# A change to a kernel

A Trainium2 kernel in Tile for eight cores. Each change is traced through the code before it is run; then its result is given, and at the end why.

## The inputs

From the reference program:

~~~python
kernel_name = 'mk_xattn_ffn_d1_seqx_r8_160c64'
~~~

The reference program's inputs, by name, type and shape, before any split over the cores:

~~~text
x: bfloat16 [4, 256, 256]
ctx_1024: bfloat16 [4, 256, 128]
L0_xattn_Wq: bfloat16 [128, 128]
L0_xattn_bq: bfloat16 [128]
L0_xattn_Wk: bfloat16 [128, 128]
L0_xattn_bk: bfloat16 [128]
L0_ffn_gate_w: bfloat16 [8, 256]
L0_ffn_w_gate: bfloat16 [8, 128, 256]
L0_ffn_w_up: bfloat16 [8, 128, 256]
L0_ffn_w_down: bfloat16 [8, 256, 128]
L0_ffn_sh_gate: bfloat16 [256, 256]
L0_ffn_sh_up: bfloat16 [256, 256]
L0_ffn_sh_down: bfloat16 [256, 256]
L0_ffn_se_gate_w: bfloat16 [1, 256]
~~~

## The kernel

This version passes the check below.

~~~python
import ml_dtypes
import numpy as np
import concourse.bass as bass
import concourse.tile as tile
from concourse import mybir
from concourse.libnrt import PhysicalAddress, get_dma_mask_from_physical, logical_to_physical_core_id
F32 = mybir.dt.float32
BF16 = mybir.dt.bfloat16
FP16 = mybir.dt.float16
ALU = mybir.AluOpType
ACTF = mybir.ActivationFunctionType
AX = mybir.AxisListType
ENG = mybir.EngineType
EPS = 1e-5
N_RANKS = 8
GROUPS = ((1, 2), (4, 5), (3, 6), (7,))
R8 = ("core_a", "core_b", "hbm")
def input_shard_spec():
    return {
        "x": (("core_a", "core_b"), "hbm", None),
        "ctx_1024": (("core_a", "core_b"), None, None),
        "L0_ffn_w_gate": (R8, None, None),
        "L0_ffn_w_up": (R8, None, None),
        "L0_ffn_w_down": (R8, None, None),
        "L0_ffn_sh_gate": (R8, None),
        "L0_ffn_sh_up": (R8, None),
        "L0_ffn_sh_down": (R8, None),
    }
def rank_phys(arm, r):
    return logical_to_physical_core_id(arm.logical - arm.logical % 8 + r)
def kernel(tc, ins, outs):
    nc = tc.nc
    with (
        tc.sbuf_pool(name="sb", bufs=1) as sb,
        tc.psum_pool(name="ps", bufs=1) as psp,
        tc.manual_schedule(),
    ):
        body(tc, nc, sb, psp, ins, outs[0])
def split_bf16(v):
    hi = float(np.float32(v).astype(ml_dtypes.bfloat16))
    lo = float(np.float32(v - hi).astype(ml_dtypes.bfloat16))
    return hi, lo
def body(tc, nc, sb, psp, ins, out):
    def sbt(name, shape, dt=BF16):
        return sb.tile(shape, dt, name=name, tag=name)
    def pst(bank, shape, dt=F32):
        return psp.tile(shape, dt, name=f"ps{bank}", tag=f"ps{bank}")
    PE, V, A, G, S = nc.tensor, nc.vector, nc.scalar, nc.gpsimd, nc.sync
    mm = PE.matmul
    wq_sb = sbt("wq_sb", [128, 128])
    wk_sb = sbt("wk_sb", [128, 128])
    ctx_sb = sbt("ctx_sb", [128, 2, 128])
    x_sb = sbt("x_sb", [128, 256])
    wg_sb = sbt("wg_sb", [128, 256])
    wu_sb = sbt("wu_sb", [128, 256])
    wd_sb = sbt("wd_sb", [128, 2, 128])
    ws_sb = sbt("ws_sb", [96, 256])
    bq_sb = sbt("bq_sb", [128, 1])
    gw_sb = sbt("gw_sb", [9, 256])
    S.dma_start(out=wq_sb[:], in_=ins["L0_xattn_Wq"][:])
    S.dma_start(out=wk_sb[:], in_=ins["L0_xattn_Wk"][:])
    S.dma_start(out=wg_sb[:], in_=ins["L0_ffn_w_gate"][:].rearrange("e h c -> (e h) c"))
    S.dma_start(out=x_sb[:], in_=ins["x"][:].rearrange("b l d -> (b l) d"))
    S.dma_start(out=wu_sb[:], in_=ins["L0_ffn_w_up"][:].rearrange("e h c -> (e h) c"))
    S.dma_start(out=gw_sb[0:8, :], in_=ins["L0_ffn_gate_w"][:])
    S.dma_start(out=wd_sb[:], in_=ins["L0_ffn_w_down"][:].rearrange("e (j p) h -> p (e j) h", p=128))
    A.preload_act_table(ACTF.Exp)
    ident = sbt("ident", [128, 128])
    junk = sbt("junk", [128, 128])
    jmat = sbt("jmat", [128, 2, 258])
    mhalf = sbt("mhalf", [128, 1], F32)
    mask = sbt("mask", [128, 9], F32)
    epsc = sbt("epsc", [128, 2])
    e_hi, e_lo = split_bf16((256 * EPS) ** 0.5)
    V.memset(ident[:], 0.0)
    V.memset(jmat[:], -1.0 / 256)
    V.memset(jmat[:, :, 256:257], 1.0 / 256)
    V.memset(junk[:], 0.0)
    V.memset(mhalf[:], -0.5)
    V.memset(mask[:, 8:9], 1.0)
    V.memset(epsc[:, 0:1], e_hi)
    V.memset(epsc[:, 1:2], e_lo)
    G.dma_start(out=ctx_sb[:], in_=ins["ctx_1024"][:].rearrange("b (p j) c -> p (b j) c", j=2))
    G.dma_start(out=bq_sb[:], in_=ins["L0_xattn_bq"][:].unsqueeze(1))
    G.affine_select(
        out=ident[:], in_=ident[:], compare_op=ALU.not_equal, fill=1.0, base=0,
        pattern=[[-1, 128]], channel_multiplier=1,
    )
    G.dma_start(out=ws_sb[0:32, :], in_=ins["L0_ffn_sh_gate"][:])
    G.dma_start(out=ws_sb[32:64, :], in_=ins["L0_ffn_sh_up"][:])
    G.dma_start(out=ws_sb[64:96, :], in_=ins["L0_ffn_sh_down"][:])
    G.dma_start(out=gw_sb[8:9, :], in_=ins["L0_ffn_se_gate_w"][:])
    for k in range(2):
        G.affine_select(
            out=jmat[:, k, 0:256], in_=jmat[:, k, 0:256], compare_op=ALU.not_equal,
            fill=1.0 - 1.0 / 256, base=k, pattern=[[-1, 256]], channel_multiplier=2,
        )
    mg = sbt("mg", [128, 2, 128])
    mu = sbt("mu", [128, 2, 128])
    ms = sbt("ms", [128, 2, 96])
    md = sbt("md", [128, 2, 128])
    wgT = sbt("wgT", [128, 8, 2, 128])
    wuT = sbt("wuT", [128, 8, 2, 128])
    wsT = sbt("wsT", [128, 8, 2, 96])
    wdT = sbt("wdT", [128, 8, 2, 128])
    every = sbt("every", [128, N_RANKS, 256])
    mine = sbt("mine", [128, 256])
    def flat(t):
        return t[:].rearrange("p r a b -> p r (a b)")
    def odd_even(t, k):
        return t[:].rearrange("p (c j) -> p j c", j=2)[:, k, :]
    with tc.collective(
        replica_groups=[list(range(N_RANKS))],
        shared_outs=[wgT[:], wuT[:], wsT[:], wdT[:], every[:]], sems=4 + len(GROUPS),
    ) as cc:
        s_g, s_u, s_s, s_d, *s_y = cc.sems
        def share(dst, src, sem):
            inc = cc.remote_dma_broadcast_einops(
                flat(dst), src[:].rearrange("p a b -> p (a b)"), remote_sem=sem, repeat="R p f -> S p R f")
            cc.wait_inc(sem, inc, acquire=[dst[:]])
        ps_j = pst(5, [128, 128])
        def warm(n):
            for _ in range(n):
                mm(ps_j[:], junk[:], junk[:], start=True, stop=True)
        warm(14)
        ps_a = pst(1, [128, 128])
        mm(ps_a[:], wq_sb[:], wk_sb[:], start=True, stop=True)
        a_hi = sbt("a_hi", [128, 128])
        a_lo = sbt("a_lo", [128, 128])
        A.copy(out=a_hi[:], in_=ps_a[:])
        ctxT = sbt("ctxT", [128, 256])
        ps_ct = [pst(0, [128, 128], BF16), pst(6, [128, 128], BF16)]
        for k in range(2):
            PE.transpose(ps_ct[k][:], ctx_sb[:, k, :], ident[:])
        for k in range(2):
            A.copy(out=ctxT[:, 128 * k:128 * k + 128], in_=ps_ct[k][:])
        V.tensor_tensor(out=a_lo[:], in0=ps_a[:], in1=a_hi[:], op=ALU.subtract)
        st1 = sbt("st1", [128, 6], F32)
        mv1 = sbt("mv1", [128, 2], F32)
        ve1 = sbt("ve1", [128, 1], F32)
        rstd1 = sbt("rstd1", [128, 1], F32)
        V.bn_stats(out=st1[:], in_=x_sb[:])
        V.bn_aggr(out=mv1[:], in_=st1[:])
        V.tensor_scalar(out=ve1[:], in0=mv1[:, 1:2], scalar1=EPS, scalar2=None, op0=ALU.add)
        u_hi = sbt("u_hi", [128, 2, 128])
        u_lo = sbt("u_lo", [128, 2, 128])
        ps_u = [pst(2, [128, 128]), pst(3, [128, 128])]
        ps_w = pst(4, [128, 2, 128], BF16)
        for c in range(2):
            PE.transpose(ps_w[:, c, :], wg_sb[:, c * 128:(c + 1) * 128], ident[:])
        for k in range(2):
            mm(ps_u[k][:], wk_sb[:], bq_sb[:].to_broadcast([128, 128]), start=True, stop=False)
        A.copy(out=mg[:], in_=ps_w[:])
        share(wgT, mg, s_g)
        for k in range(2):
            mm(ps_u[k][:], a_hi[:], ctxT[:, 128 * k:128 * k + 128], start=False, stop=False)
            mm(ps_u[k][:], a_lo[:], ctxT[:, 128 * k:128 * k + 128], start=False, stop=True)
        for k in range(2):
            A.copy(out=u_hi[:, k, :], in_=ps_u[k][:])
        for k in range(2):
            V.tensor_tensor(out=u_lo[:, k, :], in0=ps_u[k][:], in1=u_hi[:, k, :], op=ALU.subtract)
        G.tensor_tensor(out=rstd1[:], in0=ve1[:], in1=mhalf[:], op=ALU.pow)
        ps_x = pst(6, [128, 2, 128], BF16)
        for k in range(2):
            PE.transpose(ps_x[:, k, :], odd_even(x_sb, k), ident[:])
        xT = sbt("xT", [128, 2, 128])
        V.tensor_copy(out=xT[:], in_=ps_x[:])
        ps_e = [pst(0, [128, 256]), pst(1, [128, 256])]
        ps_wu = pst(5, [128, 2, 128], BF16)
        def turn_up(c):
            PE.transpose(ps_wu[:, c, :], wu_sb[:, c * 128:(c + 1) * 128], ident[:])
        mm(ps_e[0][:], u_hi[:, 0, :], ctxT[:], start=True, stop=False)
        turn_up(0)
        mm(ps_e[0][:], u_lo[:, 0, :], ctxT[:], start=False, stop=True)
        turn_up(1)
        mm(ps_e[1][:], u_hi[:, 1, :], ctxT[:], start=True, stop=False)
        mm(ps_e[1][:], u_lo[:, 1, :], ctxT[:], start=False, stop=True)
        A.copy(out=mu[:], in_=ps_wu[:])
        share(wuT, mu, s_u)
        ps_wd = pst(4, [128, 2, 224], BF16)
        for c in range(2):
            PE.transpose(ps_wd[:, c, 128:224], ws_sb[:, c * 128:(c + 1) * 128], ident[0:96, 0:96])
        for j in range(2):
            PE.transpose(ps_wd[:, j, 0:128], wd_sb[:, j, :], ident[:])
        ps_g = pst(7, [128, 2, 16], BF16)
        for k in range(2):
            PE.transpose(ps_g[:, k, 0:9], odd_even(gw_sb, k), ident[0:9, 0:9])
        pe = sbt("pe", [128, 2, 256], FP16)
        pb = sbt("pb", [128, 2, 256], FP16)
        nmax = sbt("nmax", [128, 2], F32)
        ssum = sbt("ssum", [128, 2], F32)
        rsum = sbt("rsum", [128, 2], F32)
        for k in range(2):
            V.tensor_reduce(out=nmax[:, k:k + 1], in_=ps_e[k][:], axis=AX.X, op=ALU.max, negate=True)
        for k in range(2):
            A.activation(pe[:, k, :], ps_e[k][:], ACTF.Exp, bias=nmax[:, k:k + 1], accum_out=ssum[:, k:k + 1])
        A.preload_act_table(ACTF.Silu)
        xh = sbt("xh", [128, 256])
        gwT = sbt("gwT", [128, 2, 9])
        V.tensor_scalar(out=xh[:], in0=x_sb[:], scalar1=mv1[:, 0:1], scalar2=rstd1[:], op0=ALU.subtract, op1=ALU.mult)
        ps_y = pst(6, [128, 260])
        for k in range(2):
            mm(ps_y[:, 256:257], ident[:], epsc[:, k:k + 1], start=k == 0, stop=k == 1)
        for m in range(2):
            mm(ps_y[:, 0:256], xT[:, m, :], jmat[:, m, 0:256], start=m == 0, stop=False)
        ps_xh = pst(5, [128, 2, 128], BF16)
        for k in range(2):
            PE.transpose(ps_xh[:, k, :], odd_even(xh, k), ident[:])
        ps_gc = pst(7, [128, 2, 9])
        ps_xt = [pst(0, [128, 128]), None]
        def x_part(m):
            for k in range(2):
                mm(ps_xt[m][:], jmat[:, k, 128 * m:128 * m + 128], xT[:, k, :], start=k == 0, stop=False)
        gw_hi = sbt("gw_hi", [128, 2, 9])
        gw_lo = sbt("gw_lo", [128, 2, 9])
        xhT = sbt("xhT", [128, 2, 128])
        def inverse(k):
            V.reciprocal(out=rsum[:, k:k + 1], in_=ssum[:, k:k + 1])
        def normalise(k):
            V.tensor_scalar(out=pb[:, k, :], in0=pe[:, k, :], scalar1=rsum[:, k:k + 1], scalar2=None, op0=ALU.mult)
        inverse(0)
        V.tensor_scalar(out=gwT[:], in0=ps_g[:, :, 0:9], scalar1=0.5, scalar2=None, op0=ALU.mult)
        for k in range(2):
            for m in range(2):
                mm(ps_gc[:, k, :], jmat[:, m, 0:256].rearrange("p (c j) -> p j c", j=2)[:, k, :], gwT[:, m, :], start=m == 0, stop=m == 1)
        x_part(0)
        rstd1x2 = sbt("rstd1x2", [128, 1], F32)
        normalise(0)
        inverse(1)
        V.tensor_scalar(out=rstd1x2[:], in0=rstd1[:], scalar1=2.0, scalar2=None, op0=ALU.mult)
        normalise(1)
        V.tensor_copy(out=gw_hi[:], in_=ps_gc[:])
        V.tensor_copy(out=xhT[:], in_=ps_xh[:])
        V.tensor_tensor(out=gw_lo[:], in0=ps_gc[:], in1=gw_hi[:], op=ALU.subtract)
        ptc = sbt("ptc", [128, 2, 258])
        ps_pa = [pst(2, [128, 128]), pst(3, [128, 128])]
        ps_pb = [pst(1, [128, 130]), pst(5, [128, 130])]
        for m in range(2):
            for n in range(2):
                mm(ps_pa[n][:], pb[:, m, n * 128:(n + 1) * 128], jmat[:, m, 0:128], start=m == 0, stop=m == 1)
        for n in range(2):
            for m in range(2):
                mm(ps_pb[n][:, 0:129], pb[:, m, n * 128:(n + 1) * 128], jmat[:, m, 128:257], start=m == 0, stop=m == 1)
        ps_g2 = pst(7, [128, 2, 2, 9])
        for n in range(2):
            for m in range(2):
                mm(ps_g2[:, 0, n, :], pb[:, m, n * 128:(n + 1) * 128], gw_hi[:, m, :], start=m == 0, stop=False)
                mm(ps_g2[:, 0, n, :], pb[:, m, n * 128:(n + 1) * 128], gw_lo[:, m, :], start=False, stop=m == 1)
        i = 0
        for n in range(2):
            for g in (gw_hi, gw_lo):
                mm(ps_g2[:, 1, 0, :], xT[:, n, :], g[:, n, :], start=i == 0, stop=i == 3)
                i += 1
        for n in range(2):
            V.tensor_copy(out=ptc[:, n, 0:128], in_=ps_pa[n][:])
        V.tensor_copy(out=ptc[:, 0, 128:257], in_=ps_pb[0][:, 0:129])
        A.copy(out=ptc[:, 1, 128:257], in_=ps_pb[1][:, 0:129])
        A.copy(out=ms[:], in_=ps_wd[:, :, 128:224])
        share(wsT, ms, s_s)
        rt_hi = sbt("rt_hi", [128, 2, 9])
        rt_lo = sbt("rt_lo", [128, 2, 9])
        s0 = sbt("s0", [128, 9], F32)
        s0x2 = sbt("s0x2", [128, 8], F32)
        V.tensor_copy(out=rt_hi[:], in_=ps_g2[:, 0])
        x1T = sbt("x1T", [128, 2, 128])
        def attend_t(m):
            for n in range(2):
                mm(ps_xt[m][:], ptc[:, n, 128 * m:128 * m + 128], xhT[:, n, :], start=False, stop=n == 1)
        attend_t(0)
        A.copy(out=x1T[:, 0, :], in_=ps_xt[0][:])
        ps_xt[1] = pst(3, [128, 128])
        x_part(1)
        for n in range(2):
            mm(ps_y[:, 0:256], xhT[:, n, :], ptc[:, n, 0:256], start=False, stop=n == 1)
        attend_t(1)
        V.tensor_tensor(out=rt_lo[:], in0=ps_g2[:, 0], in1=rt_hi[:], op=ALU.subtract)
        V.tensor_copy(out=s0[:], in_=ps_g2[:, 1, 0, :])
        V.tensor_scalar(out=s0x2[:], in0=s0[:, 0:8], scalar1=2.0, scalar2=None, op0=ALU.mult)
        V.tensor_copy(out=x1T[:, 1, :], in_=ps_xt[1][:])
        sq = sbt("sq", [128, 258])
        ve2 = sbt("ve2", [128, 1], F32)
        rstd2 = sbt("rstd2", [128, 1], F32)
        y_sb = sbt("y_sb", [128, 256])
        A.activation(sq[:, 0:257], ps_y[:, 0:257], ACTF.Square, scale=1.0 / 16, accum_out=ve2[:])
        G.tensor_tensor(out=rstd2[:], in0=ve2[:], in1=mhalf[:], op=ALU.pow)
        A.copy(out=md[:], in_=ps_wd[:, :, 0:128])
        share(wdT, md, s_d)
        def project(dst, w, lo, hi):
            for c in range(2):
                mm(dst, x1T[:, c, :], w[:, lo:hi, c, :], start=c == 0, stop=c == 1)
        def project_shared(dst, lo):
            for c in range(2):
                mm(dst, x1T[:, c, :], wsT[:, :, c, lo:lo + 32], start=c == 0, stop=c == 1)
        sgl = sbt("sgl", [128, 10, 128])
        act = sbt("act", [128, 10, 128])
        actT = sbt("actT", [128, 10, 128])
        diag = sbt("diag", [128, 9, 128])
        def silu(e, src):
            A.activation(sgl[:, e:e + 2, :], src, ACTF.Silu, scale=rstd2[:])
        def gate(e, src):
            V.tensor_tensor(out=act[:, e:e + 2, :], in0=src, in1=sgl[:, e:e + 2, :], op=ALU.mult)
        def diag_g(e, n):
            G.affine_select(
                out=diag[:, e:e + n, :], in_=cu[:, e:e + n].unsqueeze(2).to_broadcast([128, n, 128]),
                compare_op=ALU.is_equal, fill=0.0, base=0, pattern=[[0, n], [-1, 128]], channel_multiplier=1,
            )
        def turn(e, dst):
            mm(dst, act[:, e, :], diag[:, min(e, 8), :], start=True, stop=True)
        def down(e, last=False):
            for h in range(2):
                rhs = wdT[:, e, h, :] if e < 8 else wsT[:, 4 * h:4 * h + 4, e - 8, 64:96]
                mm(ps_o[h][:], actT[:, e, :], rhs, start=h == 0 and e == 0, stop=last)
        def pair(t):
            return t[:].rearrange("p (a b) c -> p a (b c)", a=2)
        def gu(e, bg, bu):
            g, u = pst(bg, [128, 2, 128]), pst(bu, [128, 2, 128])
            project(g[:], wgT, e, e + 2)
            project(u[:], wuT, e, e + 2)
            return g, u
        g0, u0, g2, u2 = (pst(b, [128, 2, 128]) for b in (2, 5, 1, 0))
        def half(dst, w, e, c):
            mm(dst[:], x1T[:, c, :], w[:, e:e + 2, c, :], start=c == 0, stop=c == 1)
        quad = ((g0, wgT, 0), (g2, wgT, 2), (u0, wuT, 0), (u2, wuT, 2))
        ps_s = pst(7, [128, 9])
        i = 0
        for g in (rt_hi, rt_lo):
            for n in range(2):
                mm(ps_s[:], xT[:, n, :], g[:, n, :], start=i == 0, stop=i == 3)
                i += 1
        for part in quad[:3]:
            half(*part, 0)
        for n in range(2):
            mm(ps_y[:, 258:259], xhT[:, n, :], ptc[:, n, 256:257], start=n == 0, stop=n == 1)
        half(*quad[3], 0)
        for part in quad:
            half(*part, 1)
        sc = sbt("sc", [128, 9], F32)
        top = sbt("top", [128, 8], F32)
        sc2 = sbt("sc2", [128, 8], F32)
        mu2 = sbt("mu2", [128, 1], F32)
        mhr = sbt("mhr", [128, 9], F32)
        th = sbt("th", [128, 9], F32)
        cu = sbt("cu", [128, 9], F32)
        V.scalar_tensor_tensor(out=sc[:], in0=ps_s[:], scalar=rstd1[:], in1=s0[:], op0=ALU.mult, op1=ALU.add)
        V.scalar_tensor_tensor(out=sc2[:], in0=ps_s[:, 0:8], scalar=rstd1x2[:], in1=s0x2[:], op0=ALU.mult, op1=ALU.add)
        V.max(out=top[:], in_=sc[:, 0:8])
        V.tensor_tensor(out=mu2[:], in0=ps_y[:, 258:259], in1=mv1[:, 0:1], op=ALU.add)
        V.scalar_tensor_tensor(
            out=sc[:, 0:8], in0=sc2[:], scalar=top[:, 0:1], in1=top[:, 1:2].to_broadcast([128, 8]),
            op0=ALU.subtract, op1=ALU.subtract)
        V.tensor_scalar(out=mask[:, 0:8], in0=sc2[:], scalar1=0.5, scalar2=top[:, 1:2], op0=ALU.mult, op1=ALU.is_ge)
        G.tensor_scalar(out=mhr[:], in0=mask[:], scalar1=rstd2[:], scalar2=0.5, op0=ALU.mult, op1=ALU.mult)
        V.tensor_scalar(out=y_sb[:], in0=ps_y[:, 0:256], scalar1=mu2[:], scalar2=None, op0=ALU.add)
        A.activation(th[:], sc[:], ACTF.Tanh, scale=rstd2[:])
        silu(0, g0[:])
        V.scalar_tensor_tensor(out=cu[:], in0=th[:], scalar=1.0, in1=mhr[:], op0=ALU.add, op1=ALU.mult)
        gate(0, u0[:])
        diag_g(0, 2)
        diag_g(2, 4)
        diag_g(6, 3)
        g4, u4 = pst(4, [128, 2, 128]), pst(3, [128, 2, 128])
        project(g4[:], wgT, 4, 6)
        project(u4[:], wuT, 4, 6)
        silu(2, g2[:])
        gate(2, u2[:])
        silu(4, g4[:])
        gs, us = pst(7, [128, 8, 32]), pst(6, [128, 8, 32])
        g6, u6 = pst(2, [128, 2, 128]), pst(5, [128, 2, 128])
        project_shared(gs[:], 0)
        project(g6[:], wgT, 6, 8)
        project_shared(us[:], 32)
        silu(8, pair(gs))
        gate(4, u4[:])
        t0 = pst(1, [128, 2, 128])
        turn(0, t0[:, 0, :])
        turn(1, t0[:, 1, :])
        project(u6[:], wuT, 6, 8)
        silu(6, g6[:])
        gate(8, pair(us))
        A.copy(out=actT[:, 0:2, :], in_=t0[:])
        t2 = pst(4, [128, 2, 128])
        turn(2, t2[:, 0, :])
        turn(3, t2[:, 1, :])
        ps_o = [pst(3, [128, 128]), pst(0, [128, 128])]
        mm(ps_o[1][:], ident[:], y_sb[:, 128:256], start=True, stop=False)
        gate(6, u6[:])
        t4 = pst(7, [128, 2, 128])
        turn(4, t4[:, 0, :])
        turn(5, t4[:, 1, :])
        A.copy(out=actT[:, 2:4, :], in_=t2[:])
        A.copy(out=actT[:, 4:6, :], in_=t4[:])
        t8 = pst(6, [128, 2, 128])
        turn(8, t8[:, 0, :])
        turn(9, t8[:, 1, :])
        V.tensor_copy(out=actT[:, 8:10, :], in_=t8[:])
        for e in range(2):
            down(e)
        t6 = pst(2, [128, 128])
        t7 = pst(1, [128, 128])
        turn(6, t6[:])
        turn(7, t7[:])
        A.copy(out=actT[:, 6, :], in_=t6[:])
        V.tensor_copy(out=actT[:, 7, :], in_=t7[:])
        for e in (2, 3, 4, 5, 8, 9, 6, 7):
            down(e, e == 7)
        V.tensor_tensor(out=mine[:, 0:128], in0=ps_o[0][:], in1=y_sb[:, 0:128], op=ALU.add)
        A.copy(out=mine[:, 128:256], in_=ps_o[1][:])
        loaded = (wq_sb, wk_sb, ctx_sb, x_sb, wg_sb, wu_sb, wd_sb, ws_sb, bq_sb, gw_sb, wgT, wuT, wsT, wdT)
        S.keepalive_nop([S.lower_ap(t[:]) for t in loaded])
        S.clobber_nop([S.lower_ap(t[64:96]) for t in (mg, mu, ms, md)])
        tt = sbt("tt", [128, 4], F32)
        G.tensor_tensor(out=tt[:, 0:1], in0=ve2[:], in1=mhalf[:], op=ALU.mult)
        G.tensor_tensor(out=tt[:, 1:2], in0=ve2[:], in1=mhalf[:], op=ALU.pow)
        G.tensor_scalar(out=tt[:, 2:3], in0=ve2[:], scalar1=2.0, scalar2=None, op0=ALU.mult)
        G.tensor_scalar(out=tt[:, 2:3], in0=ve2[:], scalar1=mhalf[:], scalar2=None, op0=ALU.mult)
        G.tensor_scalar(out=tt[:, 2:3], in0=ve2[:], scalar1=mhalf[:], scalar2=2.0, op0=ALU.mult, op1=ALU.mult)
        for t in (mg, mu, ms, md):
            G.memset(t[0:1, 0, 0:1], 0.0)
        out_v = out[:].rearrange("b l d -> (b l) d").rearrange("(r p) d -> p r d", p=128)
        for arm in tc.SwitchCoreId([ENG.Pool, ENG.SP], n=128):
            r = arm.logical % 8
            me = arm.pa.phys
            root = rank_phys(arm, 0)
            root_pa = PhysicalAddress.from_phys(root)
            if r != 0:
                cc.remote_dma(
                    every[:, r, :], mine[:], remote_sem=s_y[[r in g for g in GROUPS].index(True)], pid=root_pa.pnc, routing_id=root_pa.rid,
                    dma_engine_mask=get_dma_mask_from_physical(me, root),
                )
            else:
                nc.sync.dma_start(out=out_v[:, 0, :], in_=mine[:])
                S.keepalive_nop([S.lower_ap(wq_sb[:])])
                for group, sem in zip(GROUPS, s_y):
                    rows = slice(group[0], group[-1] + 1, group[-1] - group[0] if len(group) > 1 else 1)
                    total = sum(
                        bin(get_dma_mask_from_physical(rank_phys(arm, k), root)).count("1") for k in group)
                    cc.wait_inc(sem, total, acquire=[every[:, k, :] for k in group])
                    nc.sync.dma_start(out=out_v[:, rows, :], in_=every[:, rows, :])
~~~

## The check

Each version is built for the chip and then run in the instruction-level simulator with its race detector on. The run must end, and the outputs must be finite and agree with the reference within bounds. A version can fail by a data race, a semaphore race, a deadlock, NaN or inf, wrong values, a read of memory that it has not written, or a refusal by the build. The simulator fills memory that was never written with NaN and refuses most reads of bytes that still belong to an earlier tile. Tile gives a tile its slot at its first write; tiles of one tag take their slots in the order in which the code first writes them, while other ready work may be reordered; a deadlock over slots is found when the kernel is built.

## Change 1, to the kernel above

~~~diff
--- before.py
+++ after.py
@@ -410,7 +410,7 @@
         S.clobber_nop([S.lower_ap(t[64:96]) for t in (mg, mu, ms, md)])
         tt = sbt("tt", [128, 4], F32)
         G.tensor_tensor(out=tt[:, 0:1], in0=ve2[:], in1=mhalf[:], op=ALU.mult)
-        G.tensor_tensor(out=tt[:, 1:2], in0=ve2[:], in1=mhalf[:], op=ALU.pow)
+        G.scalar_tensor_tensor(out=tt[:, 1:2], in0=ve2[:], scalar=1.0, in1=mhalf[:], op0=ALU.mult, op1=ALU.pow)
         G.tensor_scalar(out=tt[:, 2:3], in0=ve2[:], scalar1=2.0, scalar2=None, op0=ALU.mult)
         G.tensor_scalar(out=tt[:, 2:3], in0=ve2[:], scalar1=mhalf[:], scalar2=None, op0=ALU.mult)
         G.tensor_scalar(out=tt[:, 2:3], in0=ve2[:], scalar1=mhalf[:], scalar2=2.0, op0=ALU.mult, op1=ALU.mult)
~~~

### Trace

1. There is one hunk. `G.tensor_tensor(out=tt[:, 1:2], in0=ve2[:], in1=mhalf[:], op=ALU.pow)` becomes `G.scalar_tensor_tensor(out=tt[:, 1:2], in0=ve2[:], scalar=1.0, in1=mhalf[:], op0=ALU.mult, op1=ALU.pow)`. It touches SBUF tiles `tt` (column 1), `ve2` and `mhalf`. No PSUM bank, no semaphore of `cc.sems`, no tag and no shape changes.

2. Shapes and dtypes. `tt` is [128, 4] F32, so `tt[:, 1:2]` is [128, 1], 4 bytes per partition at byte 4 of the row. `ve2` and `mhalf` are [128, 1] F32. All three have 128 partitions starting at partition 0 and one element each. The access is in bounds and 4-byte aligned.

3. Are the inputs written before this read? `mhalf` is filled by `V.memset(mhalf[:], -0.5)` near the start. `ve2` is written by `A.activation(sq[:, 0:257], ps_y[:, 0:257], ACTF.Square, ..., accum_out=ve2[:])`. That precedes `G.tensor_tensor(out=rstd2[:], in0=ve2[:], in1=mhalf[:], op=ALU.pow)`, which already reads both on the same engine. The new instruction reads the same bytes as the removed one, later on the Pool queue. Nothing writes `ve2` or `mhalf` after those writes, so neither operand gains a write that could race with it.

4. Does the arithmetic stay finite? The old value is ve2^(-0.5). The new value is (ve2 * 1.0)^(-0.5). Multiplication by 1.0 changes no fp32 value. `ve2` sums squares over 257 columns of `ps_y`; column 256 holds `e_hi + e_lo`, about (256 * 1e-5)^0.5 = 0.0506. Its scaled square is about 0.00256 / 256 = 1e-5, so `ve2` is positive. With other values swapped into the formula the same holds: `ve2` = 1 gives 1, `ve2` = 4 gives 0.5, and the smallest, near 1e-5, gives about 316. No NaN or inf arises.

5. Who reads the result? The lines that name `tt` are its creation and the five Pool writes: column 0, column 1, then column 2 three times. Columns 1 and 3 are never read, nor are 0 and 2. The output comes from `mine` and `every`. A rounding difference in column 1 therefore cannot reach `out`, which rules out wrong values by this edit.

6. Neighbours on Pool. Before it stands the multiply into `tt[:, 0:1]`; after it the `tensor_scalar` into `tt[:, 2:3]`. The three ranges are bytes 0–3, 4–7 and 8–11, disjoint. The Trainium skill's GPSIMD page warns that consecutive Pool instructions do not form a barrier between Q7 cores, but here each core works on its own 16 partitions and none reads the predecessor's output. The later repeats into column 2 are unchanged.

7. Does a wait or increment go with the removed line? It carries no explicit semaphore. The remote sends later use `mine`, `s_y` and `every`; the totals from `get_dma_mask_from_physical` do not depend on the number of Pool instructions. The four `G.memset(t[0:1, 0, 0:1], 0.0)` lines stay after it in the same order. Slot order is also unchanged, since `tt` is first written by the column 0 line.

8. Is the new operand form legal on Pool? Elsewhere the printed code issues this builder on `V` only: `sc`, `sc2`, the second write of `sc[:, 0:8]`, and `cu`. On `G` it issues `tensor_tensor` with `mult` and `pow`, and `tensor_scalar` with one or two ops and with pointer scalars. All operands here are in SBUF, so the PSUM prohibition is not met. The scalar is an immediate, and `pow` on Pool runs for `rstd2`. Whether Pool accepts the combined two-operator instruction is not settled by these lines, and the Trainium skill does not say. This remains the one open point: a refusal at build is possible, but no printed line shows it.

9. Weighing. Data flow, ordering, bounds, finiteness and output independence all close. The riskiest new access is the two-input Pool read of `ve2` and `mhalf`, closed by the earlier `rstd2` instruction with the same inputs. The only surviving threat is a build refusal of the instruction on this engine. The forecast is a pass, with considerable weight left on refusal.

Verdict before the run: it passes the check (chance of passing: 52 in 100).

### Result

The version was refused by the build.

~~~text
ValueError: I-469: Engine Pool is invalid for TensorScalarPtr instruction. Must be DVE. A scalar_tensor_tensor runs only on the Vector engine (DVE), and the compiler refuses the program. Use nc.vector.scalar_tensor_tensor
~~~

## Why change 1 failed

Another version passed the same check. Against the failing version:

~~~diff
--- before.py
+++ after.py
@@ -13,7 +13,7 @@
 ENG = mybir.EngineType
 EPS = 1e-5
 N_RANKS = 8
-GROUPS = ((1, 2), (4, 5), (3, 6), (7,))
+GROUPS = ((1, 2), (4, 5, 6), (3, 7))
 R8 = ("core_a", "core_b", "hbm")
 def input_shard_spec():
     return {
@@ -408,12 +408,6 @@
         loaded = (wq_sb, wk_sb, ctx_sb, x_sb, wg_sb, wu_sb, wd_sb, ws_sb, bq_sb, gw_sb, wgT, wuT, wsT, wdT)
         S.keepalive_nop([S.lower_ap(t[:]) for t in loaded])
         S.clobber_nop([S.lower_ap(t[64:96]) for t in (mg, mu, ms, md)])
-        tt = sbt("tt", [128, 4], F32)
-        G.tensor_tensor(out=tt[:, 0:1], in0=ve2[:], in1=mhalf[:], op=ALU.mult)
-        G.scalar_tensor_tensor(out=tt[:, 1:2], in0=ve2[:], scalar=1.0, in1=mhalf[:], op0=ALU.mult, op1=ALU.pow)
-        G.tensor_scalar(out=tt[:, 2:3], in0=ve2[:], scalar1=2.0, scalar2=None, op0=ALU.mult)
-        G.tensor_scalar(out=tt[:, 2:3], in0=ve2[:], scalar1=mhalf[:], scalar2=None, op0=ALU.mult)
-        G.tensor_scalar(out=tt[:, 2:3], in0=ve2[:], scalar1=mhalf[:], scalar2=2.0, op0=ALU.mult, op1=ALU.mult)
         for t in (mg, mu, ms, md):
             G.memset(t[0:1, 0, 0:1], 0.0)
         out_v = out[:].rearrange("b l d -> (b l) d").rearrange("(r p) d -> p r d", p=128)
@@ -431,7 +425,7 @@
                 nc.sync.dma_start(out=out_v[:, 0, :], in_=mine[:])
                 S.keepalive_nop([S.lower_ap(wq_sb[:])])
                 for group, sem in zip(GROUPS, s_y):
-                    rows = slice(group[0], group[-1] + 1, group[-1] - group[0] if len(group) > 1 else 1)
+                    rows = slice(group[0], group[-1] + 1, group[1] - group[0] if len(group) > 1 else 1)
                     total = sum(
                         bin(get_dma_mask_from_physical(rank_phys(arm, k), root)).count("1") for k in group)
                     cc.wait_inc(sem, total, acquire=[every[:, k, :] for k in group])
~~~

The changed line is `G.scalar_tensor_tensor(out=tt[:, 1:2], in0=ve2[:], scalar=1.0, in1=mhalf[:], op0=ALU.mult, op1=ALU.pow)`, and `G` is `nc.gpsimd`, the Pool engine. The builder turns `scalar_tensor_tensor` into a `TensorScalarPtr` instruction, and the message says "Engine Pool is invalid for TensorScalarPtr instruction. Must be DVE." The rule that decides the case comes from the message: a `scalar_tensor_tensor` runs only on the Vector engine. The values, shapes and the immediate `scalar=1.0` play no part in it; the engine named in the call is enough.

The line it replaced, `G.tensor_tensor(out=tt[:, 1:2], in0=ve2[:], in1=mhalf[:], op=ALU.pow)`, was accepted because it was a plain `tensor_tensor`, as the `rstd2` line on `G` also is. Every other printed `scalar_tensor_tensor` is issued on `V`, which protected those.

The passing version deletes the whole `tt` block, the refused line included. That removes the illegal instruction rather than hiding it, and nothing is lost, since no printed line reads `tt`. The changes to `GROUPS` and to the step of `rows` do not bear on this refusal.

On a chip. The build refuses this version, so no program exists and nothing reaches a chip.

The trace in hindsight. Step 8 reached the right question and left it open: "Whether Pool accepts the combined two-operator instruction is not settled by these lines". Step 9 then forecast a pass and named as riskiest the read of `ve2` and `mhalf`, "closed by the earlier `rstd2` instruction". That instruction is a `tensor_tensor`; it shows that the operands and `pow` work on Pool, not that another instruction form does.

The printed code pointed towards refusal. Each `scalar_tensor_tensor` stands on `V`, while `G` carries `tensor_tensor`, `tensor_scalar`, `affine_select` and `memset`. The Trainium skill's Vector engine page does name `scalar_tensor_tensor`, but in a list that also holds `tensor_tensor`, which Pool runs, so it does not settle the engine. The placement in the code is evidence, not proof: the exact rule appears only in the message.

Steps 1 to 7 stand, the values tried in step 4 included, but they concern data and order, and the build stopped before either mattered.

To carry over. When a change swaps one instruction builder for another on the same engine, check that this engine takes the new instruction form. An accepted `tensor_tensor` with the same operands and ALU operation on Pool does not show that `scalar_tensor_tensor` is legal there.
